# A change to a kernel

A Trainium2 kernel in raw Bass. Each change is traced through the code before it is run; then its result is given, and at the end why.

## The inputs

From the reference program:

~~~python
kernel_name = 'mk_gnn_ffn_d2_gnn_r8_8d4dd6'
~~~

The reference program's inputs, by name, type and shape:

~~~text
x: float32 [6250, 256]
src: int32 [206250]
dst: int32 [206250]
edge_attr_3: float32 [206250, 3]
L0_gnn_W: float32 [256, 256]
L0_gnn_a_src: float32 [8, 32]
L0_gnn_a_dst: float32 [8, 32]
L0_gnn_edge_W: float32 [256, 3]
L0_gnn_edge_b: float32 [256]
L0_gnn_bias: float32 [256]
L0_ffn_Wr: float32 [256, 8]
L0_ffn_br: float32 [8]
L0_ffn_ln_g: float32 [8, 256]
L0_ffn_ln_b: float32 [8, 256]
L0_ffn_W1: float32 [8, 256, 1024]
L0_ffn_b1: float32 [8, 1024]
L0_ffn_W2: float32 [8, 1024, 256]
L0_ffn_b2: float32 [8, 256]
L1_gnn_W: float32 [256, 256]
L1_gnn_attn_l: float32 [1, 8, 32]
L1_gnn_attn_r: float32 [1, 8, 32]
L1_gnn_bias: float32 [256]
L1_ffn_gate_w: float32 [256, 8]
L1_ffn_gate_b: float32 [8]
L1_ffn_w1: float32 [8, 256, 1024]
L1_ffn_b1: float32 [8, 1024]
L1_ffn_w2: float32 [8, 1024, 256]
L1_ffn_b2: float32 [8, 256]
~~~

## The kernel

This version passes the check below. Parts that the changes do not touch are left out, as marked.

~~~python
from contextlib import ExitStack
import numpy as np
import concourse.bass as bass
from concourse import mybir
F32 = mybir.dt.float32
BF16 = mybir.dt.bfloat16
I32 = mybir.dt.int32
I16 = mybir.dt.int16
ALU = mybir.AluOpType
ACT = mybir.ActivationFunctionType
AX_X = mybir.AxisListType.X
P = 128
N, D, E = 6250, 256, 206250
HEADS, DH = 8, 32
NT = -(-N // P)
NP = NT * P
ROW = D + HEADS
PROJ = D + 2 * HEADS
G = 512
CH = G // P
# ... lines 21 to 25 left out
WIN = 32
K3 = 3 * WIN
SB = 13
COLS = SB * HEADS
BEHIND = 31
MAXSLOT = NG + (N - 1) // WIN
# ... lines 32 to 34 left out
RING = 5
# ... lines 36 to 42 left out
assert MAXSLOT <= (2 * MAXSTEP + 3) * SB and (2 * MAXSTEP + 4) * SB <= TL and PARTS * 8 == K3
def semaphores(nc, ctx, prefix):
# ... lines 45 to 48 left out
    def sem(name):
        taken.append(nc.alloc_semaphore(prefix + name))
        return taken[-1]
    ctx.callback(retire)
    return sem
def hold(eng, sem, value, passed):
    eng.wait_ge(sem, value)
    eng.sem_inc(passed, 1)
def plan_phase(nc, io, dr):
    with ExitStack() as ctx:
        sb = lambda n, s, d: ctx.enter_context(nc.sbuf_tensor("pl_" + n, s, d))
        ps = lambda n, s: ctx.enter_context(nc.psum_tensor("pl_" + n, s, F32))
        sem = semaphores(nc, ctx, "pl_")
# ... lines 62 to 69 left out
        zero = sb("zero", [P, 7 * ROW], F32)
        zbf = sb("zbf", [WIN, 3 * D], BF16)
        npad = sb("npad", [1, BEHIND], I32)
# ... lines 73 to 92 left out
        ps_b = ps("ps_b", [P, 5, 512])
        s_in, s_end, s_attr, s_pad, s_const, s_z, s_dsp = (sem(n) for n in ("in", "end", "attr", "pad", "const", "z", "dsp"))
        s_d16, s_rec, s_ones, s_hi, s_res, s_mid, s_lo = (sem(n) for n in ("d16", "rec", "ones", "hi", "res", "mid", "lo"))
        s_row, s_bc, s_chain, s_gq, s_es, s_df, s_tabs, s_st = (sem(n) for n in ("row", "bc", "chain", "gq", "es", "df", "tabs", "st"))
        s_ds = [sem(f"ds{c}") for c in range(ST)]
# ... lines 98 to 100 left out
        def _(pool):
# ... lines 102 to 106 left out
            nc.gpsimd.memset(zero[:, :], 0.0).then_inc(s_z, 1)
            nc.gpsimd.memset(zbf[:, :], 0.0).then_inc(s_z, 1)
            nc.gpsimd.memset(npad[:, :], NP).then_inc(s_z, 1)
# ... lines 110 to 122 left out
        def _(sp):
# ... lines 124 to 146 left out
            with nc.allow_non_contiguous_dma(reason="a few hundred slots, once"):
                sp.dma_start(dr["blk"][0:TL, 0:2].rearrange("(t p) c -> p t c", p=P), blki[:, :, :]).then_inc(s_st, 16)
                sp.dma_start(dr["blk"][BEHIND:BEHIND + TL, 2:3].rearrange("(t p) c -> p t c", p=P), blki[:, :, 1:2]).then_inc(s_st, 16)
# ... lines 150 to 157 left out
        def _(act):
# ... lines 159 to 164 left out
            act.wait_ge(s_z, 3)
            for j in range(7):
                act.dma_start(dr["agg"][j * 7 * P:(j + 1) * 7 * P, :].rearrange("(p j) d -> p (j d)", p=P), zero[:, :]).then_inc(s_st, 16)
            act.dma_start(dr["agg"][NP:NP + WIN, :], zero[0:WIN, 0:ROW]).then_inc(s_st, 16)
            act.dma_start(dr["hp"][NP:NP + WIN, :, :].rearrange("n c d -> n (c d)"), zbf[:, :]).then_inc(s_st, 16)
            act.dma_start(dr["a2p"][NP:NP + WIN, :, :].rearrange("n c d -> n (c d)"), zbf[:, 0:3 * HEADS]).then_inc(s_st, 16)
            with nc.allow_non_contiguous_dma(reason="a few words, once"):
                act.dma_start(dr["blk"][0:BEHIND, 2:3].rearrange("r c -> c r"), npad[0:1, :]).then_inc(s_st, 16)
                act.dma_start(dr["blk"][TL:TL + BEHIND, 0:2], zero[0:BEHIND, 0:2].bitcast(I32)).then_inc(s_st, 16)
            act.dma_start(dr["nsf"][0:1].rearrange("(a b) -> a b", a=1), zero[0:1, 0:1]).then_inc(s_st, 16)
            act.wait_ge(s_attr, 16 * (FULL + 2))
            for t in range(GT):
                nc.scalar.copy(part[:, t, 0:3, :], attr[:, t, :, :].rearrange("p e c -> p c e")).then_inc(s_hi, 1)
            act.wait_ge(s_ones, 2)
            for t in range(GT):
                act.wait_ge(s_res, t + 1)
                nc.scalar.copy(part[:, t, 4:7, :], attr[:, t, :, :].rearrange("p e c -> p c e")).then_inc(s_mid, 1)
# ... lines 182 to 186 left out
        def _(pe):
            pe.wait_ge(s_const, 3)
            pe.wait_ge(s_row, 1)
            for n in range(5):
                mm = nc.tensor.matmul(ps_b[:, n, :], one[0:1, :], grow[0:1, n, :], start=True, stop=True)
            mm.then_inc(s_bc, 1)
        @block.vector
        def _(v):
            steps = [0]
            def done(ins):
                steps[0] += 1
                ins.then_inc(s_chain, 1)
                v.wait_ge(s_chain, steps[0])
# ... lines 200 to 222 left out
            whole(live(6), live(6), 1.0 / WIN, 0.5 / WIN - 0.5)
# ... lines 224 to 244 left out
            done(nc.vector.scalar_tensor_tensor(blkf[:, :, 1], kk[:, :], float(WIN), val[:, 0, :], ALU.mult, ALU.add))
# ... lines 246 to 253 left out
            def leftovers(t):
                v.wait_ge(s_hi, t + 1)
                seen = attr[:, t, :, :].rearrange("p e c -> p c e")
                nc.vector.tensor_tensor(seen, seen, part[:, t, 0:3, :], ALU.subtract).then_inc(s_res, 1)
# ... lines 258 to 272 left out
def node_phase(nc, io, dr, layer):
    first = layer == 0
    with ExitStack() as ctx:
        sb = lambda n, s, d: ctx.enter_context(nc.sbuf_tensor(f"n{layer}_" + n, s, d))
        ps = lambda n, s: ctx.enter_context(nc.psum_tensor(f"n{layer}_" + n, s, F32))
        sem = semaphores(nc, ctx, f"n{layer}_")
        U = 7
# ... lines 280 to 302 left out
        ps_x = ps("ps_x", [P, 2, 512])
        ps_h = ps("ps_h", [P, 2, 512])
        ps_w = ps("ps_w", [P, 2, 512])
        s_x = [sem(f"x{c}") for c in range(U)]
        s_w, s_const, s_zero, s_stat, s_var, s_std, s_chain = (sem(n) for n in ("w", "const", "zero", "stat", "var", "std", "chain"))
        s_wt, s_wtr, s_wa, s_wrdy, s_amat, s_xg, s_xt, s_xts, s_h, s_row, s_p0, s_r1, s_p1, s_p2, s_a2, s_a2s = (
            sem(n) for n in ("wt", "wtr", "wa", "wrdy", "amat", "xg", "xt", "xts", "h", "row", "p0", "r1", "p1", "p2", "a2", "a2s"))
        s_st = [sem(f"st{k}") for k in range(U)]
# ... lines 311 to 314 left out
        def _(sp):
# ... lines 316 to 329 left out
            for t in range(NT):
                k = t % U
                sp.wait_ge(s_row, t + 1)
                sp.dma_start(dr["table"][t * P:(t + 1) * P, :], row[:, k, 0:ROW]).then_inc(s_st[k], 16)
# ... lines 334 to 361 left out
        def _(pe):
            pe.wait_ge(s_const, 5)
            pe.wait_ge(s_w, 48)
            for o in range(2):
                for i in range(2):
                    mm = nc.tensor.transpose(ps_x[:, i, o * P:(o + 1) * P], w_in[:, o, i * P:(i + 1) * P], ident[:, :])
            mm.then_inc(s_wt, 1)
# ... lines 369 to 371 left out
            for i in range(2):
                for o in range(2):
                    mm = nc.tensor.matmul(ps_w[:, i, 0:2 * HEADS], by_out[:, o, i * P:(i + 1) * P], amat[:, o, :], start=(o == 0), stop=(o == 1))
            mm.then_inc(s_wa, 1)
            def turn(t):
# ... lines 377 to 379 left out
                for c in range(2):
                    mm = nc.tensor.transpose(ps_x[:, t % 2, c * P:(c + 1) * P], xg[:, t % U, c * P:(c + 1) * P], ident[:, :])
                mm.then_inc(s_xt, 1)
            def project(t):
# ... lines 384 to 386 left out
                for c in range(2):
                    mm = nc.tensor.matmul(ps_h[:, t % 2, 0:PROJ], xt[:, t % U, c, :], w[:, c, :], start=(c == 0), stop=(c == 1))
                mm.then_inc(s_h, 1)
# ... lines 390 to 397 left out
        def _(act):
            act.wait_ge(s_wt, 1)
            if first:
                nc.scalar.copy(w[:, :, 0:D], ps_x[:, 0:2, 0:D]).then_inc(s_wtr, 1)
            else:
                nc.scalar.copy(w_tr[:, :, :], ps_x[:, 0:2, 0:D]).then_inc(s_wtr, 1)
                nc.scalar.copy(w[:, :, 0:D], w_in[:, :, :]).then_inc(s_wtr, 1)
            act.wait_ge(s_wa, 1)
            nc.scalar.copy(w[:, :, D:PROJ], ps_w[:, :, 0:2 * HEADS]).then_inc(s_wtr, 1)
# ... lines 407 to 410 left out
            def copy_x(t):
                act.wait_ge(s_xt, t + 1)
                nc.scalar.copy(xt[:, t % U, :, :], ps_x[:, t % 2, 0:D].rearrange("p (c n) -> p c n", c=2)).then_inc(s_xts, 1)
            def copy_h(t):
# ... lines 415 to 419 left out
                if first:
                    nc.scalar.copy(hp[:, k, 0, :], ps_h[:, t % 2, 0:D]).then_inc(s_p0, 1)
                nc.scalar.copy(row[:, k, :], ps_h[:, t % 2, 0:PROJ]).then_inc(s_row, 1)
# ... lines 423 to 429 left out
        def _(v):
            steps = [0]
            def done(ins):
                steps[0] += 1
                ins.then_inc(s_chain, 1)
                v.wait_ge(s_chain, steps[0])
# ... lines 436 to 472 left out
            def logits(t):
                v.wait_ge(s_row, t + 1)
                nc.vector.tensor_copy(a2f[:, t, :], row[:, t % U, ROW:PROJ]).then_inc(s_a2, 1)
# ... lines 476 to 492 left out
def edge_phase(nc, io, dr, layer):
    first = layer == 0
    with ExitStack() as ctx:
        sb = lambda n, s, d: ctx.enter_context(nc.sbuf_tensor(f"e{layer}_" + n, s, d))
        ps = lambda n, s: ctx.enter_context(nc.psum_tensor(f"e{layer}_" + n, s, F32))
        sem = semaphores(nc, ctx, f"e{layer}_")
        OHW = SB * CH * WIN
        SELW = SB * WIN
        WIDE = 2 * COLS - HEADS
        KEEP = 6
        PAD_M = P - WIN
# ... lines 504 to 506 left out
        tab = sb("tab", [1, (TL + BEHIND) * 3], I32)
        q3 = sb("q3", [P, 1], F32)
        miota = sb("miota", [P, WIN], F32)
        pm = sb("pm", [P, WIN], F32)
# ... lines 511 to 515 left out
        oh = sb("oh", [P, 2, OHW + PAD_M], F32)
        sel = sb("sel", [P, 2, SELW + PAD_M], F32)
        at = sb("at", [K3, RING, 2, G], I16)
        ohT = sb("ohT", [K3, 2, G], BF16)
        rows = sb("rows", [P, 2, SB, CH, ROW], F32)
        fr = sb("fr", [COLS, 2, REC], BF16)
        link = sb("link", [1, 2, HEADS * LINKS + 1], F32)
        y = sb("y", [COLS, G], F32)
        bmax = sb("bmax", [COLS, G], F32)
        mx = sb("mx", [COLS, G], F32)
        z = sb("z", [COLS, G], F32)
        wT = sb("wT", [COLS, G], F32)
# ... lines 528 to 532 left out
        mcol = sb("mcol", [1, 2, COLS], F32)
        alog = sb("alog", [P, CH, COLS], F32)
        cf = sb("cf", [COLS, 2], F32)
        res = sb("res", [P, KEEP + 1, ROW], F32)
        cs = sb("cs", [P, ROW], F32)
        if first:
# ... lines 539 to 548 left out
            lk, fmax, near = sb("lk", [COLS, G], F32), sb("fmax", [COLS, G], F32), mx
            nodes, lags = miota, pm
            ps_enc = ps("ps_enc", [P, 512])
            ps_hd = ps("ps_hd", [P, 2, 512])
        else:
            aw = sb("aw", [K3, RING, WIDE], BF16)
            ps_k, ps_f, ps_i = ps("ps_k", [P, 512]), ps("ps_f", [P, 512]), ps("ps_i", [P, 512])
            lk, fmax, near = ps_k[0:COLS, :], ps_f[0:COLS, :], ps_f[0:COLS, :]
            nodes, lags = ps_i[:, 0:WIN], ps_i[:, WIN:2 * WIN]
        ps_X = ps("ps_X", [P, 512])
        ps_o = ps("ps_o", [P, 512])
        ps_w = ps("ps_w", [P, 2, CH, P])
        ps_s = ps("ps_s", [P, 512])
        s_nb, s_const, s_w, s_wp, s_we, s_init, s_ready = (sem(n) for n in ("nb", "const", "w", "wp", "we", "init", "ready"))
        s_ld = [sem(f"ld{r}") for r in range(RING)]
        s_ei, s_ns, s_fr, s_rows = ([sem(f"{n}{k}") for k in range(2)] for n in ("ei", "ns", "fr", "rows"))
# ... lines 565 to 582 stand in the diff
            return SB - KEEP if s < KEEP else KEEP if s < 2 * KEEP else SB
        def behind(s):
            return 5 if s < 4 else 4 if s < 12 else SB
        def steps_of(eng):
            eng.wait_ge(s_nb, 32)
            return eng.value_load(nbi[0:1, 0:1], min_val=1, max_val=MAXSTEP)
        block = ctx.enter_context(nc.Block())
        @block.sync
        def _(sp):
# ... lines 592 to 603 left out
            def tables(t, k):
                with nc.allow_non_contiguous_dma(reason="an edge's numbers go to the partition that its row goes to"):
                    sp.dma_start(eidx[:, k, :, :], dr["eslot"][bass.ds(t, SB), :, :].rearrange("t p c -> p t c")).then_inc(s_ei[k], 16)
                sp.dma_start(ns[:, k, :], dr["nsf"][bass.ds(t, SB + 1)].partition_broadcast(P)).then_inc(s_ns[k], 16)
            def flags(t, k):
                sp.dma_start(fr[:, k, :], dr["rec"][bass.ds(t, SB), :].unsqueeze(1).to_broadcast([SB, HEADS, REC])).then_inc(s_fr[k], 16)
                sp.dma_start(link[0:1, k, 0:HEADS * LINKS].rearrange("a (h x) -> a h x", h=HEADS)[:, :, 1:LINKS - 1],
                             dr["flg"][bass.ds(t, SB), :].rearrange("(a t) c -> a (t c)", a=1).unsqueeze(1).to_broadcast([1, HEADS, 2 * SB])
                             ).then_inc(s_fr[k], 16)
            def load(r, g, n):
                if first:
                    sp.dma_start(at[:, r, :, :].rearrange("q c e -> q (c e)"),
                                 dr["grp"][bass.ds(g, 1), :, :, :].rearrange("a m c e -> a m (c e)").to_broadcast([K3 // PARTS, PARTS, 2 * G])
                                 ).then_inc(s_ld[r], 16)
                    sp.dma_start(hp[:, r, :], dr["hp"][bass.ds(n, WIN), :, :].rearrange("n p d -> (n p) d")).then_inc(s_ld[r], 16)
                else:
                    sp.dma_start(at[:, r, 1, :], dr["grp"][bass.ds(g, 1), 0, 1, :].to_broadcast([K3, G])).then_inc(s_ld[r], 16)
                    with nc.allow_non_contiguous_dma(reason="eight logits of a node's three parts"):
# ... lines 622 to 628 stand in the diff
                tables(b * SB, b)
                flags(b * SB, b)
            sp.wait_ge(s_nb, 32)
            for t in range(2 * SB):
                s = t % SB
                if t >= behind(s):
                    sp.wait_ge(s_hd if first else s_xa, (t - behind(s) + 1) * PER)
                g, n, _ = entry(t)
                load(ring(s), g, n)
# ... lines 638 to 642 left out
                if t == SB + 6:
                    sp.wait_ge(s_lk, 1)
                    sp.wait_ge(s_dn, 2)
                    tables(2 * SB, 0)
            sp.sem_inc(s_out, OUT0)
            steps = steps_of(sp)
# ... lines 649 to 664 stand in the diff
                for q in range(2):
                    phase(i * 2 + (1 + q), 1 - q)
            for j in range(BEHIND):
# ... lines 668 to 676 stand in the diff
            nc.gpsimd.memset(one[:, :], 1.0).then_inc(s_const, 1)
            pool.wait_ge(s_const, 2)
            nc.gpsimd.affine_select(out=ident[:, :], in_=ident[:, :], compare_op=ALU.not_equal, fill=1.0, base=0,
                                    pattern=[[-1, P]], channel_multiplier=1).then_inc(s_const, 1)
            nc.gpsimd.iota(miota[:, :], pattern=[[1, WIN]], base=0, channel_multiplier=0,
                           allow_small_or_imprecise_dtypes=True).then_inc(s_const, 1)
            nc.gpsimd.iota(pm[:, :], pattern=[[-1, WIN]], base=0, channel_multiplier=1,
# ... lines 684 to 694 left out
            def gather(k, s):
                for j in range(CH):
                    pool.indirect_dma_start(rows[:, k, s, j, :], None, dr["table"][:, :],
                                            bass.IndirectOffsetOnAxis(eidx[:, k, s, j:j + 1], 0)).then_inc(s_rows[k], 16)
            for k in range(2):
                pool.wait_ge(s_ei[k], 16)
                for s in range(SB):
                    gather(k, s)
            steps = steps_of(pool)
# ... lines 704 to 710 stand in the diff
                phase(i * 2 + 1, 1, i + 1)
                phase(i * 2 + 2, 0, i + 2)
        @block.tensor
        def _(pe):
            pe.wait_ge(s_const, 9 if first else 6)
            pe.wait_ge(s_ready, 1)
            if first:
                pe.wait_ge(s_we, 16 * 9)
            pe.sem_inc(s_o, O0)
            def enc(b, s, h):
# ... lines 721 to 745 stand in the diff
                for s in range(SB):
                    if s == 2:
                        free_scores(b)
                    if first:
                        for h in range(2):
                            enc(b, s, h)
# ... lines 752 to 754 left out
                        score_owner(b, s - 2)
                if first:
                    for s in range(SB - 2, SB):
                        score(b, s, 0, True)
                        score(b, s, 1, True)
                else:
# ... lines 761 to 797 stand in the diff
                    total(b, k, s)
                    if pre and s == 2:
                        free_scores(n)
                    if first and pre:
                        for h in range(2):
# ... lines 803 to 830 left out
            steps = steps_of(pe)
            par = lambda s: s % 2
            phase(0, 0, True, True)
            with pe.Fori(0, steps) as i:
# ... lines 835 to 837 left out
            phase(steps * 2 + 1, 1, False, True)
            phase(steps * 2 + 2, 0, False, False)
        @block.scalar
        def _(act):
            act.wait_ge(s_ready, 1)
            act.sem_inc(s_ev, EV0)
# ... lines 844 to 876 stand in the diff
                        sources(m, 1 - k, turns)
                        leak(m)
                    if turn and s == 6:
                        fade(m)
                    if turn and s == 9:
# ... lines 882 to 895 left out
            steps = steps_of(act)
            phase(0, 0, True, True, 0)
            with act.Fori(0, steps) as i:
                phase(i * 2 + 1, 1, True, True, i + 1)
                phase(i * 2 + 2, 0, True, True, i + 1)
            phase(steps * 2 + 1, 1, False, True, steps + 1)
            phase(steps * 2 + 2, 0, False, False, 0)
        @block.vector
        def _(v):
            steps = [0]
            def done(ins):
                steps[0] += 1
                ins.then_inc(s_init, 1)
                v.wait_ge(s_init, steps[0])
# ... lines 910 to 912 left out
            nc.vector.memset(res[:, :, :], 0.0)
            nc.vector.memset(cs[:, :], 0.0)
            for k in range(2):
                nc.vector.memset(oh[:, k, OHW:OHW + PAD_M], 0.0)
                done(nc.vector.memset(sel[:, k, SELW:SELW + PAD_M], 0.0))
# ... lines 918 to 921 left out
            if first:
                done(nc.vector.memset(hwide[:, :, :], 0.0))
                done(nc.vector.memset(w_enc[:, :], 0.0))
                done(nc.vector.tensor_copy(hwide[:, :, COLS - HEADS:COLS], hmask[:, :, :]))
# ... lines 926 to 930 left out
                done(nc.vector.tensor_tensor(w_rest[:, :], w_rest[:, :], w_part[:, 1, :], ALU.subtract))
                nc.vector.tensor_copy(w_part[:, 2, :], w_rest[:, :]).then_inc(s_wp, 1)
            else:
                done(nc.vector.memset(aw[:, :, :], 0.0))
                done(nc.vector.tensor_copy(nodes, miota[:, :]))
# ... lines 936 to 967 stand in the diff
                nc.vector.tensor_tensor(sel[:, k, 0:SELW].rearrange("p (x m) -> p x m", m=WIN),
# ... lines 969 to 1015 stand in the diff
            def phase(b, k, pre, turn, turns, next_turns):
                m, n = b + 1, b + 2
                if pre:
                    node_ids(n, k, next_turns)
                if first and pre:
# ... lines 1021 to 1068 left out
            steps = steps_of(v)
            par = lambda s: s % 2
            phase(0, 0, True, True, 0, 1)
            with v.Fori(0, steps) as i:
# ... lines 1073 to 1076 left out
            phase(steps * 2 + 1, 1, False, True, steps + 1, 0)
            phase(steps * 2 + 2, 0, False, False, 0, 0)
TB = 256
SUB = TB // P
EXP, FF = 8, 1024
FC = FF // P
DC = D // P
CAP = -(-(5 * N) // (4 * EXP))
R = 7
# ... lines 1086 to 1089 left out
def ffn_phases(nc, io, dr, layer, src, rows_in, out):
    first = layer == 0
# ... lines 1092 to 1099 left out
    with ExitStack() as outer:
# ... lines 1101 to 1103 left out
        with ExitStack() as ctx:
            sb = lambda n, s, d: ctx.enter_context(nc.sbuf_tensor(f"r{layer}_" + n, s, d))
            ps = lambda n, s: ctx.enter_context(nc.psum_tensor(f"r{layer}_" + n, s, F32))
            sem = semaphores(nc, ctx, f"r{layer}_")
            ag = sb("ag", [P, 2, R, ROW], F32)
# ... lines 1109 to 1127 left out
            oh = sb("oh", [P, 2, NT, EXP], F32)
# ... lines 1129 to 1139 left out
            ps_x = ps("ps_x", [P, 3, 512])
            ps_l = ps("ps_l", [P, 512 // EXP, EXP])
            ps_c = ps("ps_c", [P, 2, 512])
            s_x = [sem(f"x{c}") for c in range(R)]
            s_ag = [sem(f"ag{c}") for c in range(2)]
            s_w, s_const, s_zero, s_fill, s_sum, s_chain, s_stat, s_var, s_std, s_agu, s_xtn = (
                sem(n) for n in ("w", "const", "zero", "fill", "sum", "chain", "stat", "var", "std", "agu", "xtn"))
            s_xg, s_t, s_xT, s_l, s_lg, s_pick, s_cnt, s_slot, s_sc, s_pp, s_pa, s_pv, s_soft, s_exp, s_in = (
                sem(n) for n in ("xg", "t", "xT", "l", "lg", "pick", "cnt", "slot", "sc", "pp", "pa", "pv", "soft", "exp", "in"))
            s_kept, s_w1 = sem("kept"), sem("w1")
            s_top = [sem(f"top{c}") for c in range(R)]
# ... lines 1151 to 1185 left out
            def _(pool):
# ... lines 1187 to 1205 left out
                if first:
                    for t in range(NT):
                        if t % R == 0:
                            pool.wait_ge(s_w1, t // R + 1)
                        pool.indirect_dma_start(xb[:, :], bass.IndirectOffsetOnAxis(slot_i[:, 1, t:t + 1], 0),
                                                xt[:, t, :], None).then_inc(s_sc, 16)
                    pool.wait_ge(s_sc, 16 * NT)
# ... lines 1213 to 1216 left out
            def _(pe):
                pe.wait_ge(s_const, 8)
                pe.wait_ge(s_w, 48)
                def turn(i, k):
                    hold(pe, s_xg, i * R + (k + 1), s_pp)
                    hold(pe, s_xT, i * R + (k + 1), s_pp)
                    for c in range(DC):
                        mm = nc.tensor.transpose(ps_x[:, pslot(k), c * P:(c + 1) * P], xg[:, k, c * P:(c + 1) * P], ident[:, :])
                    mm.then_inc(s_t, 1)
                def logits(i, k):
                    hold(pe, s_xT, i * R + (k + 3), s_pp)
                    for c in range(DC):
                        mm = nc.tensor.matmul(ps_l[:, bass.ds(i * R + k, 1), :], xT[:, k, c, :], wr[:, c, :], start=(c == 0), stop=(c == DC - 1))
                    mm.then_inc(s_l, 1)
# ... lines 1231 to 1242 left out
            def _(act):
# ... lines 1244 to 1249 left out
                with act.Fori(0, NT // R) as i:
                    for k in range(R):
                        hold(act, s_t, i * R + (k + R + 1), s_pa)
                        nc.scalar.copy(xT[:, k, :, :], ps_x[:, pslot(k), 0:D].rearrange("p (c n) -> p c n", c=DC)).then_inc(s_xT, 1)
                act.wait_ge(s_soft, 1)
                nc.scalar.activation(pr[:, :, :], tmp[:, :, :], ACT.Exp).then_inc(s_exp, 1)
            @block.vector
            def _(v):
                steps = [0]
                def done(ins):
                    steps[0] += 1
                    ins.then_inc(s_chain, 1)
                    v.wait_ge(s_chain, steps[0])
# ... lines 1263 to 1272 left out
                for c in range(R):
                    v.wait_ge(s_x[c], 32 if first and c == R - 1 else 16)
                    v.wait_ge(s_ag[c % 2], 16 * (c // 2 + 1))
                    rows = xs[:, c * R:(c + 1) * R, :]
                    sums, dens = ag[:, c % 2, :, 0:D], ag[:, c % 2, :, D:ROW]
                    ts(dens, dens, 1e-10, None, ALU.max)
                    done(nc.vector.reciprocal(dens, dens))
                    for r in range(R):
                        tt(ag[:, c % 2, r, 0:D].rearrange("p (h c) -> p h c", h=HEADS), ag[:, c % 2, r, 0:D].rearrange("p (h c) -> p h c", h=HEADS),
                           ag[:, c % 2, r, D:ROW].unsqueeze(2).to_broadcast([P, HEADS, DH]), ALU.mult)
                    tt(rows, rows, bias[:, :].unsqueeze(1).to_broadcast([P, R, D]), ALU.add)
                    tt(rows, rows, sums, ALU.add)
# ... lines 1285 to 1333 left out
                v.wait_ge(s_exp, 1)
# ... lines 1335 to 1338 left out
                for c in range(top):
# ... lines 1340 to 1343 left out
                    tt(oh[:, c, :, :], tmp[:, :, :], wide(c1[:, 5, :]), ALU.is_equal)
                    if c + 1 < top:
                        done(nc.vector.scalar_tensor_tensor(pr[:, :, :], oh[:, c, :, :], -2.0, pr[:, :, :], ALU.mult, ALU.add))
                if first:
# ... lines 1348 to 1351 left out
                    tt(pick[:, :, :], oh[:, 0, :, :], oh[:, 1, :, :], ALU.add)
                    tt(pick[:, :, :], pick[:, :, :], wide(valid[:, :]), ALU.mult)
                else:
                    tt(pick[:, :, :], oh[:, 0, :, :], wide(valid[:, :]), ALU.mult)
# ... lines 1356 to 1369 left out
                if not first:
                    tt(tmp[:, :, :], pos[:, :, :], oh[:, 0, :, :], ALU.mult)
# ... lines 1372 to 1375 left out
                for c in range(top):
                    tt(tmp[:, :, :], pos[:, :, :], oh[:, c, :, :], ALU.mult)
# ... lines 1378 to 1401 left out
        with ExitStack() as ctx:
            sb = lambda n, s, d: ctx.enter_context(nc.sbuf_tensor(f"x{layer}_" + n, s, d))
            ps = lambda n, s: ctx.enter_context(nc.psum_tensor(f"x{layer}_" + n, s, F32))
            sem = semaphores(nc, ctx, f"x{layer}_")
# ... lines 1406 to 1417 left out
            wt = sb("wt", [P, 2, SUB], F32)
# ... lines 1419 to 1423 left out
            ps_x = ps("ps_x", [P, DC, TB])
            ps_h = ps("ps_h", [P, 4, 512])
            ps_y = ps("ps_y", [P, SUB, 512])
            s_const, s_t, s_xT, s_h, s_act, s_y, s_yc, s_pp, s_pa, s_pv, s_ps = (
                sem(n) for n in ("const", "t", "xT", "h", "act", "y", "yc", "pp", "pa", "pv", "ps"))
            s_ldx = [sem(f"ldx{k}") for k in range(2)]
            s_ldw = [sem(f"ldw{k}") for k in range(2)]
            s_sc = [sem(f"sc{k}") for k in range(2)]
            s_gx = [sem(f"gx{k}") for k in range(2)]
            s_ix, s_add, s_mul, s_fl, s_pq, s_free = (sem(n) for n in ("ix", "add", "mul", "fl", "pq", "free"))
# ... lines 1434 to 1438 left out
            def _(sp):
# ... lines 1440 to 1453 left out
                with sp.Fori(0, pairs) as i:
                    for k in range(2):
                        hold(sp, s_yc, i * 2 + (k + 2), s_ps)
                        load(i * 2 + (k + 2), k)
                for k in range(2):
                    hold(sp, s_ldx[k], pairs * n_ldx + n_ldx, s_ps)
                    hold(sp, s_ldw[k], pairs * n_ldw + n_ldw, s_ps)
            @block.gpsimd
            def _(pool):
# ... lines 1463 to 1470 left out
                with pool.Fori(0, pairs) as i:
                    for k in range(2):
# ... lines 1473 to 1478 left out
                        for s in range(SUB):
                            if first:
                                pool.indirect_dma_start(out[:, :], bass.IndirectOffsetOnAxis(idx[:, k, s:s + 1], 0),
                                                        y[:, k, s, :], None, compute_op=ALU.add).then_inc(s_sc[k], 16)
                            else:
                                pool.indirect_dma_start(out[:, :], bass.IndirectOffsetOnAxis(idx[:, k, s:s + 1], 0),
                                                        y[:, k, s, :], None, bounds_check=N - 1, oob_is_err=False).then_inc(s_sc[k], 16)
                        hold(pool, s_sc[k], i * n_sc + n_sc, s_pq)
                        pool.sem_inc(s_free, 1)
            @block.tensor
            def _(pe):
                pe.wait_ge(s_const, 2)
                def turn(k):
                    for c in range(DC):
                        for s in range(SUB):
                            mm = nc.tensor.transpose(ps_x[:, c, s * P:(s + 1) * P],
                                                     xin[:, k, s, 0:D].rearrange("p (m c) -> p c m", c=DC)[:, c, :], ident[:, :])
                    mm.then_inc(s_t, 1)
# ... lines 1497 to 1499 left out
                with pe.Fori(0, pairs) as i:
                    for k in range(2):
                        hold(pe, s_ldw[k], i * n_ldw + n_ldw, s_pp)
                        hold(pe, s_xT, i * 2 + (k + 1), s_pp)
                        for j in range(FC):
                            hold(pe, s_act, i * (2 * FC) + (k * FC + j + 1), s_pp)
                            for c in range(DC):
                                mm = nc.tensor.matmul(ps_h[:, j % 4, 0:TB],
                                                      w1[:, k, c, :].rearrange("p (m j) -> p j m", j=FC)[:, j, :],
                                                      xT[:, k, c, :], start=(c == 0), stop=(c == DC - 1))
                            mm.then_inc(s_h, 1)
                        hold(pe, s_ldx[1 - k], (i + k) * n_ldx + n_ldx, s_pp)
                        turn(1 - k)
                        hold(pe, s_yc, i * 2 + (k + 1), s_pp)
                        for j in range(FC):
                            hold(pe, s_act, i * (2 * FC) + (k * FC + j + 5), s_pp)
                            for s in range(SUB):
                                mm = nc.tensor.matmul(ps_y[:, s, 0:D], hT[:, k, j, s * P:(s + 1) * P], w2[:, k, j, :],
                                                      start=(j == 0), stop=(j == FC - 1))
                        mm.then_inc(s_y, 1)
            @block.scalar
            def _(act):
                act.sem_inc(s_act, 4)
                pairs = act.value_load(cnt_i[0:1, 0:1], min_val=1, max_val=(nblk_max + 1) // 2)
                with act.Fori(0, pairs) as i:
                    for k in range(2):
                        for j in range(FC):
                            hold(act, s_h, i * (2 * FC) + (k * FC + j + 1), s_pa)
# ... lines 1528 to 1530 left out
            def _(v):
# ... lines 1532 to 1539 left out
                def rows_of(k, noted):
# ... lines 1541 to 1544 left out
                    nc.vector.tensor_copy(wt[:, k, :], xin[:, k, :, D + 1]).then_inc(s_ix, 1)
# ... lines 1546 to 1555 left out
                with v.Fori(0, pairs) as i:
                    for k in range(2):
                        hold(v, s_t, i * 2 + (k + 2), s_pv)
                        affine(1 - k)
                        hold(v, s_y, i * 2 + (k + 1), s_pv)
# ... lines 1561 to 1566 left out
                        if first:
                            for s in range(SUB):
                                ins = nc.vector.tensor_scalar(y[:, k, s, :], y[:, k, s, :], wt[:, k, s:s + 1], None, ALU.mult)
                            ins.then_inc(s_add, 1)
                        else:
                            for s in range(SUB):
                                ins = nc.vector.tensor_scalar(y[:, k, s, :], y[:, k, s, :], wt[:, k, s:s + 1], None, ALU.mult)
# ... lines 1574 to 1588 left out
def scratch(nc):
    dr = {}
    for name, shape, dt in (("dsp", [NG, 2, G], I32), ("grp", [NG, PARTS, 2, G], I16), ("eslot", [TL, P, 2 * CH], I32),
                            ("rec", [TL, REC], BF16), ("blk", [TL + BEHIND, 3], I32), ("nsf", [1 + TL], F32),
# ... lines 1593 to 1624 left out
~~~

## The check

Each version is built for the chip and then run in the instruction-level simulator with its race detector on. The run must end, and the outputs must be finite and agree with the reference within bounds. A version can fail by a data race, a semaphore race, a deadlock, NaN or inf, wrong values, a read of memory that it has not written, or a refusal by the build. The simulator fills memory that was never written with NaN and refuses most reads of bytes that still belong to an earlier tile.

## Change 1, to the kernel above

~~~diff
--- before.py
+++ after.py
@@ -565,18 +565,21 @@
         s_nid, s_dn, s_oht, s_enc, s_hd, s_relu, s_u, s_xa = (sem(n) for n in ("nid", "dn", "oht", "enc", "hd", "relu", "u", "xa"))
         s_X, s_y, s_lk, s_f, s_b, s_turn, s_q, s_f8, s_mr, s_mc, s_al, s_d, s_col, s_phi, s_phb, s_cf, s_m = (
             sem(n) for n in ("X", "y", "lk", "f", "b", "turn", "q", "f8", "mr", "mc", "al", "d", "col", "phi", "phb", "cf", "m"))
-        s_z, s_exp, s_wt, s_wc, s_sc, s_cs, s_o, s_ev, s_out = (sem(n) for n in ("z", "exp", "wt", "wc", "sc", "cs", "o", "ev", "out"))
-        s_pv, s_pp, s_pa, s_ps, s_pg = (sem(n) for n in ("pv", "pp", "pa", "ps", "pg"))
+        s_z, s_exp, s_wt, s_wc, s_sc, s_cs, s_o, s_ev, s_out, s_used = (sem(n) for n in ("z", "exp", "wt", "wc", "sc", "cs", "o", "ev", "out", "used"))
+        s_ps, s_pg = (sem(n) for n in ("ps", "pg"))
         N_LD = 32
         N_ROWS = 16 * SB * CH
         EV0, O0, OUT0 = 10, SB, 16
-        CF, PH = 2 * COLS, 2 * COLS + 2
+        CF, PH, ACC = 2 * COLS, 2 * COLS + 2, 2 * COLS + 16
+        assert PH + HEADS <= ACC and ACC + ROW <= 512
         PER = 2 if first else 1
         row_of = lambda tile: tile[0:1, :].rearrange("a (h x) -> a h x", h=HEADS)
         def ring(s):
             return s % 4 if s < 12 else 4
         def loads_of(b, s):
             return b * (3 * N_LD) + (s // 4 + 1) * N_LD if s < 12 else b * N_LD + N_LD
+        def sums(k, s):
+            return ps_s[:, ACC:ACC + ROW] if (k * SB + s) % 2 else ps_o[:, 0:ROW]
         def kept(s):
             return s % KEEP if s < 2 * KEEP else KEEP
         def since(s):
@@ -622,7 +625,7 @@
                         sp.dma_start(aw[:, r, COLS - HEADS:COLS], dr["a2p"][bass.ds(n, WIN), :, :].rearrange("n p d -> (n p) d")).then_inc(s_ld[r], 16)
             def store(t, s, n):
                 hold(sp, s_out, t * 16 - (32 * SB - OUT0), s_ps)
-                hold(sp, s_ev, t - (BEHIND - 1 - EV0), s_ps)
+                sp.wait_ge(s_ev, t - (BEHIND - 1 - EV0))
                 sp.dma_start(dr["agg"][bass.ds(n, WIN), :], res[0:WIN, kept((s - BEHIND) % SB), :]).then_inc(s_out, 16)
             sp.wait_ge(s_ready, 1)
             for b in range(2):
@@ -649,16 +652,16 @@
             def phase(b, k):
                 for s in range(SB):
                     t = b * SB + (2 * SB + s)
-                    hold(sp, s_hd if first else s_xa, t * PER - (behind(s) - 1) * PER, s_ps)
+                    sp.wait_ge(s_hd if first else s_xa, t * PER - (behind(s) - 1) * PER)
                     g, n, back = entry(t)
                     load(ring(s), g, n)
                     store(t, s, back)
                     if s == 2:
-                        hold(sp, s_z, b + 1, s_ps)
+                        sp.wait_ge(s_z, b + 1)
                         flags(t - 2, k)
                     if s == 6:
-                        hold(sp, s_lk, b + 2, s_ps)
-                        hold(sp, s_dn, b * 2 + 4, s_ps)
+                        sp.wait_ge(s_lk, b + 2)
+                        sp.wait_ge(s_dn, b * 2 + 4)
                         tables(t + (SB - 6), 1 - k)
             phase(0, 0)
             with sp.Fori(0, steps) as i:
@@ -668,9 +671,9 @@
                 t = steps * (2 * SB) + (3 * SB + j)
                 _, _, back = entry(t)
                 store(t, j % SB, back)
-            hold(sp, s_out, steps * (32 * SB) + (16 * SB + 16 * BEHIND + OUT0), s_ps)
-            hold(sp, s_ei[1], steps * 16 + 32, s_ps)
-            hold(sp, s_ns[1], steps * 16 + 32, s_ps)
+            sp.wait_ge(s_out, steps * (32 * SB) + (16 * SB + 16 * BEHIND + OUT0))
+            sp.wait_ge(s_ei[1], steps * 16 + 32)
+            sp.wait_ge(s_ns[1], steps * 16 + 32)
         @block.gpsimd
         def _(pool):
             nc.gpsimd.memset(ident[:, :], 0.0).then_inc(s_const, 1)
@@ -704,7 +707,7 @@
             def phase(b, k, turn):
                 hold(pool, s_ei[k], turn * 16 + 16, s_pg)
                 for s in range(SB):
-                    hold(pool, s_o, b * SB + (O0 + s + 1), s_pg)
+                    hold(pool, s_used, b * SB + (s + 1), s_pg)
                     gather(k, s)
             phase(0, 0, 1)
             with pool.Fori(0, steps) as i:
@@ -721,25 +724,25 @@
                 t = b * SB + s
                 free = not isinstance(t, int) or t > 0
                 if h == 0:
-                    hold(pe, s_oht, t + 1, s_pp)
+                    pe.wait_ge(s_oht, t + 1)
                 if free:
-                    hold(pe, s_u, t * 2 + (h - 1), s_pp)
+                    pe.wait_ge(s_u, t * 2 + (h - 1))
                 if free or h == 1:
-                    hold(pe, s_relu, t * 2 + h, s_pp)
+                    pe.wait_ge(s_relu, t * 2 + h)
                 nc.tensor.matmul(ps_enc[:, :], w_enc[:, h * P:(h + 1) * P], at[:, ring(s), 0, :].bitcast(BF16),
                                  start=True, stop=True).then_inc(s_enc, 1)
                 nc.tensor.matmul(ps_hd[:, h, :], hp[:, ring(s), h * P:(h + 1) * P], ohT[:, par(s), :],
                                  start=True, stop=True).then_inc(s_hd, 1)
             def free_scores(b):
                 if not (isinstance(b, int) and b == 0):
-                    hold(pe, s_lk, b, s_pp)
+                    pe.wait_ge(s_lk, b)
             def score(b, s, h, last):
                 if last:
-                    hold(pe, s_u, (b * SB + s) * 2 + (h + 1), s_pp)
+                    pe.wait_ge(s_u, (b * SB + s) * 2 + (h + 1))
                 nc.tensor.matmul(ps_X[0:COLS, :], hwide[:, h, COLS - HEADS * (s + 1):2 * COLS - HEADS * (s + 1)], u[:, par(s), h, :],
                                  start=(s == 0 and h == 0), stop=False, skip_group_check=True).then_inc(s_xa, 1)
             def score_owner(b, s):
-                hold(pe, s_oht, b * SB + (s + 1), s_pp)
+                pe.wait_ge(s_oht, b * SB + (s + 1))
                 nc.tensor.matmul(ps_X[0:COLS, :], aw[:, ring(s), COLS - HEADS * (s + 1):2 * COLS - HEADS * (s + 1)], ohT[:, par(s), :],
                                  start=(s == 0), stop=False, skip_group_check=True).then_inc(s_xa, 1)
             def products(b):
@@ -761,37 +764,38 @@
                     score_owner(b, SB - 2)
                     score_owner(b, SB - 1)
             def logits(b):
-                hold(pe, s_al, b + 1, s_pp)
+                pe.wait_ge(s_al, b + 1)
                 for j in range(CH):
                     mm = nc.tensor.matmul(ps_X[0:COLS, j * P:(j + 1) * P], alog[:, j, :], ident[:, :],
                                           start=False, stop=True, skip_group_check=True)
                 mm.then_inc(s_X, 1)
             def turned(b):
-                hold(pe, s_b, b + 1, s_pp)
+                pe.wait_ge(s_b, b + 1)
                 nc.tensor.transpose(ps_s[0:1, 0:COLS], bmax[:, 0:1], ident[0:COLS, 0:COLS])
                 nc.tensor.transpose(ps_s[0:1, COLS:2 * COLS], bmax[:, G - 1:G], ident[0:COLS, 0:COLS]).then_inc(s_turn, 1)
             def columns(b):
-                hold(pe, s_mc, b + 1, s_pp)
+                pe.wait_ge(s_mc, b + 1)
                 for n in range(2):
                     nc.tensor.matmul(ps_s[0:COLS, CF + n:CF + n + 1], mcol[0:1, n, :], one[0:1, 0:1], start=True, stop=True)
-                hold(pe, s_phi, b + 1, s_pp)
+                pe.wait_ge(s_phi, b + 1)
                 nc.tensor.matmul(ps_s[:, PH:PH + HEADS], one[0:1, :], phi[0:1, :], start=True, stop=True).then_inc(s_col, 1)
             def weights(b, k):
-                hold(pe, s_exp, b + 1, s_pp)
+                pe.wait_ge(s_exp, b + 1)
                 for j in range(CH):
                     mm = nc.tensor.transpose(ps_w[:, k, j, 0:COLS], wT[:, j * P:(j + 1) * P], ident[0:COLS, 0:COLS])
                 mm.then_inc(s_wt, 1)
             def total(b, k, s):
                 t = b * SB + s
-                hold(pe, s_sc, t + 1, s_pp)
-                hold(pe, s_ev, t + EV0, s_pp)
+                pe.wait_ge(s_sc, t + 1)
                 for j in range(CH):
                     at_j = (s * CH + j) * WIN
-                    nc.tensor.matmul(ps_o[:, 0:ROW], oh[:, k, at_j:at_j + P], rows[:, k, s, j, :], start=(j == 0), stop=False)
+                    mm = nc.tensor.matmul(sums(k, s), oh[:, k, at_j:at_j + P], rows[:, k, s, j, :], start=(j == 0), stop=False)
+                mm.then_inc(s_used, 1)
                 if s == 0:
-                    hold(pe, s_cs, b * 2 + 2, s_pp)
+                    pe.wait_ge(s_cs, b * 2 + 2)
+                pe.wait_ge(s_ev, t + EV0)
                 seen = cs[:, :] if s == 0 else res[:, kept(s - 1), :]
-                nc.tensor.matmul(ps_o[:, 0:ROW], sel[:, k, s * WIN:s * WIN + P], seen, start=False, stop=True).then_inc(s_o, 1)
+                nc.tensor.matmul(sums(k, s), sel[:, k, s * WIN:s * WIN + P], seen, start=False, stop=True).then_inc(s_o, 1)
             def phase(b, k, pre, turn):
                 m, n = b + 1, b + 2
                 for s in range(SB):
@@ -844,33 +848,33 @@
             def relu(b, s):
                 t = b * SB + s
                 for h in range(2):
-                    hold(act, s_enc, t * 2 + (h + 1), s_pa)
+                    act.wait_ge(s_enc, t * 2 + (h + 1))
                     nc.scalar.activation(encr[:, h, :], ps_enc[:, :], ACT.Relu).then_inc(s_relu, 1)
             def sources(b, k, turn):
-                hold(act, s_rows[k], turn * N_ROWS + N_ROWS, s_pa)
+                act.wait_ge(s_rows[k], turn * N_ROWS + N_ROWS)
                 nc.scalar.copy(alog[:, :, :].rearrange("p j (s h) -> p s j h", h=HEADS), rows[:, k, :, :, D:ROW]).then_inc(s_al, 1)
             def leak(b):
-                hold(act, s_X, b + 1, s_pa)
+                act.wait_ge(s_X, b + 1)
                 nc.scalar.activation(y[:, :], ps_X[0:COLS, :], ACT.Copy, scale=0.2).then_inc(s_y, 1)
             def fade(b):
-                hold(act, s_d, b + 1, s_pa)
+                act.wait_ge(s_d, b + 1)
                 nc.scalar.activation(phi[0:1, :], dphi[0:1, :], ACT.Exp).then_inc(s_phi, 1)
             def power(b):
-                hold(act, s_z, b + 1, s_pa)
+                act.wait_ge(s_z, b + 1)
                 nc.scalar.activation(wT[:, :], z[:, :], ACT.Exp).then_inc(s_exp, 1)
             def place(b, k):
-                hold(act, s_wt, b + 1, s_pa)
+                act.wait_ge(s_wt, b + 1)
                 nc.scalar.copy(rows[:, k, :, :, D:ROW], ps_w[:, k, :, 0:COLS].rearrange("p j (s h) -> p s j h", h=HEADS)).then_inc(s_wc, 1)
-            def evict(b, s):
+            def evict(b, k, s):
                 t = b * SB + s
-                hold(act, s_o, t + (1 + O0), s_pa)
+                act.wait_ge(s_o, t + (1 + O0))
                 if not isinstance(t, int) or t + BEHIND - 2 * SB + 1 >= since(s):
-                    hold(act, s_out, t * 16 + 16 * (BEHIND - 2 * SB + 2 - since(s)), s_pa)
-                nc.scalar.copy(res[0:WIN, kept(s), :], ps_o[0:WIN, 0:ROW]).then_inc(s_ev, 1)
+                    act.wait_ge(s_out, t * 16 + 16 * (BEHIND - 2 * SB + 2 - since(s)))
+                nc.scalar.copy(res[0:WIN, kept(s), :], sums(k, s)[0:WIN, :]).then_inc(s_ev, 1)
             def phase(b, k, pre, turn, turns):
                 m, n = b + 1, b + 2
                 for s in range(SB):
-                    evict(b, s)
+                    evict(b, k, s)
                     if first and pre:
                         relu(n, s)
                     if turn and s == 1:
@@ -936,32 +940,32 @@
                 done(nc.vector.tensor_copy(lags, pm[:, :]))
                 v.sem_inc(s_ready, 1)
             def node_ids(b, k, turn):
-                hold(v, s_ns[k], turn * 16 + 16, s_pv)
+                v.wait_ge(s_ns[k], turn * 16 + 16)
                 nc.vector.tensor_scalar(nid[:, k, :], ns[0:K3, k, 1:SB + 1], q3[0:K3, 0:1], None, ALU.add).then_inc(s_nid, 1)
-                hold(v, s_nid, b + 1, s_pv)
+                v.wait_ge(s_nid, b + 1)
             def owners(b, k, s, p):
                 t = b * SB + s
-                hold(v, s_ld[ring(s)], loads_of(b, s), s_pv)
+                v.wait_ge(s_ld[ring(s)], loads_of(b, s))
                 if not isinstance(t, int) or t >= 2:
-                    hold(v, s_hd if first else s_xa, t * PER - PER, s_pv)
+                    v.wait_ge(s_hd if first else s_xa, t * PER - PER)
                 nc.vector.tensor_scalar(ohT[:, p, :], at[:, ring(s), 1, :], nid[:, k, s:s + 1], None, ALU.is_equal).then_inc(s_oht, 1)
             def products(b, s, p):
                 t = b * SB + s
                 for h in range(2):
-                    hold(v, s_relu, t * 2 + (h + 1), s_pv)
-                    hold(v, s_hd, t * 2 + (h + 1), s_pv)
+                    v.wait_ge(s_relu, t * 2 + (h + 1))
+                    v.wait_ge(s_hd, t * 2 + (h + 1))
                     if not isinstance(t, int) or t >= 2:
-                        hold(v, s_xa, t * 2 + (h - 3), s_pv)
+                        v.wait_ge(s_xa, t * 2 + (h - 3))
                     nc.vector.scalar_tensor_tensor(u[:, p, h, :], encr[:, h, :], adst[:, h:h + 1], ps_hd[:, h, :],
                                                    ALU.add, ALU.mult).then_inc(s_u, 1)
             def distances(b, k, turn):
-                hold(v, s_ei[k], turn * 16 + 16, s_pv)
-                hold(v, s_ns[k], turn * 16 + 16, s_pv)
+                v.wait_ge(s_ei[k], turn * 16 + 16)
+                v.wait_ge(s_ns[k], turn * 16 + 16)
                 nc.vector.tensor_tensor(dn[:, :, :], eidx[:, k, :, CH:2 * CH], ns[:, k, 1:SB + 1].unsqueeze(2).to_broadcast([P, SB, CH]),
                                         ALU.subtract).then_inc(s_dn, 1)
                 nc.vector.tensor_tensor(dd[:, :], ns[:, k, 1:SB + 1], ns[:, k, 0:SB], ALU.subtract).then_inc(s_dn, 1)
             def one_hots(b, k):
-                hold(v, s_dn, b * 2 + 2, s_pv)
+                v.wait_ge(s_dn, b * 2 + 2)
                 nc.vector.tensor_tensor(oh[:, k, 0:OHW].rearrange("p (x m) -> p x m", m=WIN),
                                         dn[:, :, :].rearrange("p s j -> p (s j)").unsqueeze(2).to_broadcast([P, SB * CH, WIN]),
                                         nodes[:, :].unsqueeze(1).to_broadcast([P, SB * CH, WIN]), ALU.is_equal)
@@ -969,47 +973,47 @@
                                         dd[:, :].unsqueeze(2).to_broadcast([P, SB, WIN]),
                                         lags[:, :].unsqueeze(1).to_broadcast([P, SB, WIN]), ALU.is_equal)
             def largest(b):
-                hold(v, s_y, b + 1, s_pv)
+                v.wait_ge(s_y, b + 1)
                 nc.vector.tensor_tensor(lk[:, :], ps_X[0:COLS, :], y[:, :], ALU.max).then_inc(s_lk, 1)
             def runs_forth(b, k, turn):
-                hold(v, s_fr[k], turn * 32 + 32, s_pv)
-                hold(v, s_lk, b + 1, s_pv)
+                v.wait_ge(s_fr[k], turn * 32 + 32)
+                v.wait_ge(s_lk, b + 1)
                 nc.vector.tensor_tensor_scan(fmax[:, :], fr[:, k, 0:G], lk[:, :], 0.0, ALU.add, ALU.max).then_inc(s_f, 1)
             def runs_back(b, k):
-                hold(v, s_f, b + 1, s_pv)
+                v.wait_ge(s_f, b + 1)
                 nc.vector.tensor_tensor_scan(bmax[:, ::-1], fr[:, k, G:0:-1], fmax[:, ::-1], 0.0, ALU.add, ALU.max).then_inc(s_b, 1)
             def chain(b, k):
                 nc.vector.tensor_copy(row_of(qrow)[:, :, 0], row_of(mrow)[:, :, LINKS - 2]).then_inc(s_q, 1)
-                hold(v, s_turn, b + 1, s_pv)
+                v.wait_ge(s_turn, b + 1)
                 nc.vector.tensor_copy(row_of(qrow)[:, :, 1:LINKS - 1].rearrange("a h (s n) -> a n s h", n=2),
                                       ps_s[0:1, 0:2 * COLS].rearrange("a (n s h) -> a n s h", n=2, h=HEADS)).then_inc(s_q, 1)
-                hold(v, s_q, b * 2 + 2, s_pv)
+                v.wait_ge(s_q, b * 2 + 2)
                 nc.vector.tensor_tensor_scan(frow[0:1, :], link[0:1, k, 0:HEADS * LINKS], qrow[0:1, :], 0.0, ALU.add, ALU.max).then_inc(s_f8, 1)
-                hold(v, s_f8, b + 1, s_pv)
+                v.wait_ge(s_f8, b + 1)
                 nc.vector.tensor_tensor_scan(mrow[0:1, ::-1], link[0:1, k, HEADS * LINKS:0:-1], frow[0:1, ::-1], 0.0,
                                              ALU.add, ALU.max).then_inc(s_mr, 1)
-                hold(v, s_mr, b + 1, s_pv)
+                v.wait_ge(s_mr, b + 1)
                 nc.vector.tensor_copy(mcol[0:1, :, :].rearrange("a n (s h) -> a n s h", h=HEADS),
                                       row_of(mrow)[:, :, 1:LINKS - 1].rearrange("a h (s n) -> a n s h", n=2)).then_inc(s_mc, 1)
                 nc.vector.tensor_tensor(dphi[0:1, :], row_of(qrow)[:, :, 0], row_of(mrow)[:, :, 0], ALU.subtract).then_inc(s_d, 1)
             def peaks(b, k):
-                hold(v, s_col, b + 1, s_pv)
+                v.wait_ge(s_col, b + 1)
                 nc.vector.tensor_copy(cf[:, :], ps_s[0:COLS, CF:CF + 2]).then_inc(s_cf, 1)
-                hold(v, s_cf, b + 1, s_pv)
+                v.wait_ge(s_cf, b + 1)
                 nc.vector.scalar_tensor_tensor(near[:, :], fr[:, k, G + 1:2 * G + 1], cf[:, 0:1], bmax[:, :], ALU.add, ALU.max).then_inc(s_m, 1)
-                hold(v, s_m, b * 2 + 1, s_pv)
+                v.wait_ge(s_m, b * 2 + 1)
                 nc.vector.scalar_tensor_tensor(mx[:, :], fr[:, k, 2 * G + 1:REC], cf[:, 1:2], near[:, :], ALU.add, ALU.max).then_inc(s_m, 1)
-                hold(v, s_m, b * 2 + 2, s_pv)
+                v.wait_ge(s_m, b * 2 + 2)
                 nc.vector.tensor_tensor(z[:, :], lk[:, :], mx[:, :], ALU.subtract).then_inc(s_z, 1)
             def carried(b):
-                hold(v, s_ev, b * SB + EV0, s_pv)
+                v.wait_ge(s_ev, b * SB + EV0)
                 last = kept(SB - 1)
                 nc.vector.tensor_tensor(cs[0:WIN, 0:D].rearrange("p (h c) -> p h c", h=HEADS), res[0:WIN, last, 0:D].rearrange("p (h c) -> p h c", h=HEADS),
                                         ps_s[0:WIN, PH:PH + HEADS].unsqueeze(2).to_broadcast([WIN, HEADS, DH]), ALU.mult).then_inc(s_cs, 1)
                 nc.vector.tensor_tensor(cs[0:WIN, D:ROW], res[0:WIN, last, D:ROW], ps_s[0:WIN, PH:PH + HEADS], ALU.mult).then_inc(s_cs, 1)
             def scaled(b, k, s):
                 if s == 0:
-                    hold(v, s_wc, b + 1, s_pv)
+                    v.wait_ge(s_wc, b + 1)
                 part = rows[:, k, s, :, 0:D].rearrange("p j (h c) -> p j h c", h=HEADS)
                 nc.vector.tensor_tensor(part, part, ps_w[:, k, :, s * HEADS:(s + 1) * HEADS].unsqueeze(3).to_broadcast([P, CH, HEADS, DH]), ALU.mult).then_inc(s_sc, 1)
             ahead = 1 if first else 0
~~~

### Trace

1. Hunks in order.
 - Semaphore list: `s_used` is added; `s_pv, s_pp, s_pa` go.
 - Constants: `ACC = 2*COLS + 16`, one assert, and `sums(k, s)`, which picks `ps_o[:, 0:ROW]` or `ps_s[:, ACC:ACC+ROW]`.
 - SP: `store` keeps its hold on `s_out`; its other holds become plain waits.
 - Pool: gather now waits on `s_used`, `b*SB + s + 1`, in place of `s_o`.
 - PE: holds become waits; `total` writes `sums(k, s)`, increments `s_used` after the fourth one-hot matmul, and moves the `s_ev` wait below it.
 - ScalarE: `evict` takes `k` and reads `sums(k, s)[0:WIN, :]`.
 - VectorE: holds become waits.

2. Space and operands. COLS = 13*8 = 104, CF = 208, PH = 210, ACC = 224, ROW = 264. PH + 8 = 218 <= 224 and 224 + 264 = 488 <= 512, so the assert holds and the matmul output stays in one 2 KiB bank. No PSUM is added. The output and the read are fp32 at 4-byte offsets, and ScalarE may read PSUM. The operands are legal.

3. Do the two accumulators really alternate? k=0: s=0 gives 0, `ps_o`; s=1 gives `ps_s`; s=12 gives `ps_o`. k=1: s=0 gives 13, `ps_s`; s=12 gives 25, `ps_s`. The next k=0, s=0 gives `ps_o`. Every two neighbouring totals differ, block crossings included.

4. Can total t overwrite a sum not yet evicted? Its accumulator was last used by total t-2. Before total t-1's last matmul PE passed `pe.wait_ge(s_ev, t + EV0)` with t-1, which is 10 + (t-1), reached once evict t-2 has completed. Total t comes later on PE, so the accumulator bytes are free. The last matmul of total t reads `res[kept(s-1)]` after evict t-1, by its own `s_ev` wait.

5. Can gather overwrite rows too soon? `s_used` starts at 0 and rises once per total, so block 0, s=0 waits for 1, the middle s=6 for 7 and s=12 for 13; block 1 starts at 14. The increment sits on the fourth matmul reading `rows[:, k, s, j, :]`. The Trainium skill's tensor page states that matmuls start and complete in program order, so the first three are done too. The `sel` matmul does not read rows. This closes.

6. Do the removed holds lose an order? Each becomes `wait_ge` with the same semaphore and value on the same engine. The increments went to bookkeeping semaphores that no printed line waits on. `done` and `node_ids` already rely on bare waits. Uses of the dropped names in left-out lines cannot be seen. `s_ps` and `s_pg` are still defined for the remaining holds.

7. Could moving `s_ev` deadlock? At s=0 PE waits `s_cs` at b*2+2; `carried` waits `s_ev` at b*SB+EV0, which is evict of total b*SB-1, already issued on PE. That evict needs `s_o` from total t-1 and `s_out` from stores, neither of which needs total t. For block 0, `s_ev` is seeded with 10, so `carried(0)` passes. There is no cycle.

8. Do groups in `ps_s` destroy each other's bits? `total` is five consecutive PE matmuls, from `start=(j == 0)` to `stop=True`. `turned` and `columns` are issued between totals, so no group is open when they clear bits. A clear leaves data alone, so the phi row in columns 210 to 217 survives later totals. Values are safe.

9. Now the bank itself. `ps_s` is one 2 KiB bank. Before the change PE wrote it only in `turned` and `columns`, and VectorE read it in `chain`, `peaks` and `carried`. Now PE totals write it every other s, and ScalarE reads it in `evict`. The PSUM page says that two engines in one bank and quadrant collide even at disjoint columns, reads against reads included. So disjoint columns, which the new assert checks, do not settle it.

10. First pair: PE's four matmuls of total s=0 in a k=1 block, into `ps_s` columns 224 to 487, against `carried(b)` reading `ps_s[0:WIN, PH:PH + HEADS]`. PE waits only for `s_sc` t+1 before them; `s_cs` is waited afterwards. `carried` waits for `s_ev` of the previous block's last evict. In the passing code those matmuls went to `ps_o`. Is `scaled(b, k, 0)` behind `carried(b)` on VectorE? The calling lines are left out. If it is issued before `carried(b)`, nothing orders the two, and `carried` may read while PE writes quadrant 0.

11. Second pair: `evict` against `turned`. `turned(m)` waits only `s_b`. That traces through `s_f` and `s_lk` to `s_y`, from `leak(m)`, which ScalarE issues at s=1 after evict 1. So evicts up to s=1 are covered, and no later one. Let `turned(m)` follow total s_a on PE. The last evict PE has waited for is s_a-1, so evict s_a may still be reading. In one of the two k values `sums(k, s_a)` is in `ps_s`, because 13 is odd. For any s_a above 1, ScalarE's read of partitions 0 to 31 and PE's transpose write to partition 0 of the same bank are unordered. Placement is in left-out lines, but the scans after `leak` make s_a <= 1 unlikely.

12. Third pair: `chain` reads `ps_s[0:1, 0:2 * COLS]` after `s_turn`. Evict s_a, if in `ps_s`, can read beside it, and the next `ps_s` total can write beside it unless its `scaled` comes later on VectorE. No printed wait orders the evict with `chain`. `columns` is partly better: `s_phi` comes from `fade` after evict 6, but its two CF matmuls precede that wait.

13. Byte races, from steps 4 and 5, are closed, and values and progress are sound. The remaining fault is the sharing of bank `ps_s` by three engines without bank-wide ordering. That is forecast as a data race of the PSUM bank kind, met in the first layer's edge phase. The doubts are that the call positions are left out and that bytes alone do not overlap; a check by bytes only would let the version through.

Verdict before the run: it fails with a data race (chance of passing: 40 in 100).

### Result

The version failed with a data race.

~~~text
PsumBankConflict: PSUM bank conflict (core 0): PE WRITE(e0_ps_s) and the earlier DVE READ(e0_ps_s) both use PSUM bank 7, partitions 0-31, and nothing orders them: the earlier instruction is DVE instruction #459 and engine PE is only synchronized with DVE instructions through #457.
Prior Instruction I-9256 : DVE TensorCopy wait:S[e0_turn]>=2 out=[dt.float32@e0_qrow_set+1:[[224, 1], [1, 2], [2, 13], [28, 8]]] in=[dt.float32@e0_ps_s_set:[[512, 1], [1, 208]]]  update:S[e0_q]++1
Current Instruction I-6375 :  PE Matmult wait:S[e0_sc]>=8 out=[dt.float32@e0_ps_s_set+224:[[512, 128], [1, 264]]] in=[dt.float32@e0_rows_set+7392:[[27456, 128], [1, 264]], dt.float32@e0_oh_set+896:[[3520, 128], [1, 128]]] start_tensor_calc=True stop_tensor_calc=False tile_size=(128, 128) tile_position=(0, 0) 
~~~

## Trying a fix

Step 12 found this: PE's first one-hot matmul of total 7 (`s_sc` >= 8, offset 224) writes `ps_s` beside `chain(1)`, instruction #459 (`s_turn` >= 2), while PE knows DVE through #457. Moving both accumulators into separate quadrants of `ps_o` cures steps 10 to 12.

~~~diff
--- before.py
+++ after.py
@@ -571,6 +571,5 @@
         N_ROWS = 16 * SB * CH
         EV0, O0, OUT0 = 10, SB, 16
-        CF, PH, ACC = 2 * COLS, 2 * COLS + 2, 2 * COLS + 16
-        assert PH + HEADS <= ACC and ACC + ROW <= 512
+        CF, PH = 2 * COLS, 2 * COLS + 2
         PER = 2 if first else 1
         row_of = lambda tile: tile[0:1, :].rearrange("a (h x) -> a h x", h=HEADS)
@@ -580,5 +579,5 @@
             return b * (3 * N_LD) + (s // 4 + 1) * N_LD if s < 12 else b * N_LD + N_LD
         def sums(k, s):
-            return ps_s[:, ACC:ACC + ROW] if (k * SB + s) % 2 else ps_o[:, 0:ROW]
+            return ps_o[WIN:2 * WIN, 0:ROW] if (k * SB + s) % 2 else ps_o[0:WIN, 0:ROW]
         def kept(s):
             return s % KEEP if s < 2 * KEEP else KEEP
@@ -790,5 +789,5 @@
                 for j in range(CH):
                     at_j = (s * CH + j) * WIN
-                    mm = nc.tensor.matmul(sums(k, s), oh[:, k, at_j:at_j + P], rows[:, k, s, j, :], start=(j == 0), stop=False)
+                    mm = nc.tensor.matmul(sums(k, s), oh[:, k, at_j:at_j + WIN], rows[:, k, s, j, :], start=(j == 0), stop=False)
                 mm.then_inc(s_used, 1)
                 if s == 0:
@@ -796,5 +795,5 @@
                 pe.wait_ge(s_ev, t + EV0)
                 seen = cs[:, :] if s == 0 else res[:, kept(s - 1), :]
-                nc.tensor.matmul(sums(k, s), sel[:, k, s * WIN:s * WIN + P], seen, start=False, stop=True).then_inc(s_o, 1)
+                nc.tensor.matmul(sums(k, s), sel[:, k, s * WIN:s * WIN + WIN], seen, start=False, stop=True).then_inc(s_o, 1)
             def phase(b, k, pre, turn):
                 m, n = b + 1, b + 2
~~~

Only 32 sum rows are evicted, so M=32 loses nothing. PE then fills one quadrant while ScalarE reads the other; reuse after two totals stays behind `s_ev`, and `ps_s` has its old users again. No wait or PSUM byte is added. The risks are the build's handling of output start partition 32, the ScalarE copy from partitions 32 to 63 into 0 to 31, and a second fault in later blocks behind the first one. Chance of passing: 77 in 100.

The patched version passed the check.

The pass confirms that the simulator accepts both totals in one bank when their quadrants differ, and the ScalarE copy from partitions 32 to 63 into 0 to 31; the patched version was not run on a chip. The patch cures the fault and keeps the two accumulators, `s_used` and the later `s_ev` wait. It gives up the 128-partition output, so these matmuls no longer read the `PAD_M` columns of `oh` and `sel`.

## Why change 1 failed

The rule, from the message and the PSUM page, is per bank and 32-partition quadrant, so disjoint columns order nothing. Before the change the totals and evicts used `ps_o`, not `ps_s`. The PSUM page says a TensorE write against a VectorE read there raises an error and spoils reads, so on a chip the run could end with that error and `qrow` could get wrong data whenever the two overlap (not run).

The trace in hindsight. Steps 9 and 12 decided it: step 9 stated the bank-wide rule, and step 12 named the pair, "the next `ps_s` total can write beside it unless its `scaled` comes later on VectorE". The result settles that proviso: nothing PE had waited for came after the copy. Step 12 left this hanging on unseen call positions and named it third, behind the `carried` pair.

Step 6 is false in "`done` and `node_ids` already rely on bare waits": before the change `node_ids` used `hold(v, s_ns[k], turn * 16 + 16, s_pv)` and a hold on `s_nid`; of the two, only `done` used a bare wait.

Steps 10 and 11 rest on left-out call positions. The message confirms neither pair; the patched version has neither, since its totals and evicts stay out of `ps_s`. Steps 11 and 12 also overlook `s_relu`: in the first layer, in blocks where `pre` is true, `relu(n, s)` follows evict s on ScalarE, and both `enc` on PE and `products` on VectorE wait for it, so "The last evict PE has waited for is s_a-1" and "No printed wait orders the evict with `chain`" hold in those blocks only if `turned` and `chain` come before those waits.

To carry over. When an accumulator moves into spare columns of a PSUM bank already in use, list every engine that reads or writes that bank and find a wait ordering each cross-engine pair in a shared quadrant; disjoint columns order nothing.
